# A change to a kernel

A Trainium2 kernel in raw Bass. Each change is traced through the code before it is run; then its result is given, and at the end why.

## The inputs

The reference program's inputs, by name, type and shape:

~~~text
x: float32 [64, 64, 256]
cond_1024: float32 [64, 256]
L0_cond_Wx: float32 [256, 1024]
L0_cond_Wh: float32 [256, 1024]
L0_cond_b: float32 [1024]
L0_ffn_w_gate: float32 [768, 256]
L0_ffn_w_up: float32 [768, 256]
L0_ffn_w_down: float32 [256, 768]
L1_cond_Wx: float32 [256, 256]
L1_cond_Wh: float32 [256, 256]
L1_cond_b: float32 [256]
L1_ffn_router_w: float32 [256, 8]
L1_ffn_router_b: float32 [8]
L1_ffn_sw1: float32 [256, 512]
L1_ffn_sb1: float32 [512]
L1_ffn_sw2: float32 [512, 256]
L1_ffn_sb2: float32 [256]
L1_ffn_rw1: float32 [8, 256, 512]
L1_ffn_rb1: float32 [8, 512]
L1_ffn_rw2: float32 [8, 512, 256]
L1_ffn_rb2: float32 [8, 256]
~~~

## The kernel

This version passes the check below. Parts that the changes do not touch are left out, as marked.

~~~python
from contextlib import ExitStack
import concourse.bass as bass
from concourse import mybir
ALU = mybir.AluOpType
ACT = mybir.ActivationFunctionType
AX = mybir.AxisListType
F32 = mybir.dt.float32
F16 = mybir.dt.float16
I16 = mybir.dt.int16
U16 = mybir.dt.uint16
I32 = mybir.dt.int32
U32 = mybir.dt.uint32
ds = bass.ds
P = 128
N = 64
T = 64
D = 256
KD = D // P
SC = KD * N
TILES = T // 2
GATES = 4 * D
I0 = 768
IT = I0 // P
H1 = 512
HT = H1 // P
E = 8
SLOTS = E + 1
SUPERS = 8
SUPER_T = T // SUPERS
GROUP = 3
CH = 4
PAIRS = TILES // 2
NEXT = ((0, 1), (2, 3), (4,), (5,))
BLOCK = 1024
BLOCKS = CH * IT
WBLK = 32
PIECES = 3 * I0 // P
QMAX = 32767.0
TINY = 1e-12
WS = 256.0
BIAS_SLOTS0 = GATES // P
BIAS_SLOTS1 = D // P
GATE_ORDER = [0, 1, 2, 3, 6, 7, 4, 5]
EARLY_FILLS = 4
REGION = T * N
TOP_K = 2
HALVES = 2
UROWS = HALVES * P
UNITS = T * N * TOP_K // UROWS + E
DUMMY = E
ROW = 2 * D + 2 * 2 * SLOTS
W_AT = D
DST_AT = D + SLOTS
RING = 4
NOWHERE = 1.0e6
K_DST, K_LANE, K_BASE, K_UNIT = 0, TILES, TILES + HALVES, TILES + HALVES + E
K_COLS = K_UNIT + UNITS
def mixed_layers(nc, a, rows_dram, pairs_dram, out):
    with ExitStack() as ctx:
        def sb(name, shape, dt):
            return ctx.enter_context(nc.sbuf_tensor(name, shape, dt))
        def sem(name):
            return ctx.enter_context(nc.semaphore(name))
        ps = ctx.enter_context(nc.psum_tensor("ps", [P, 8, 512], F32))
        big = sb("big", [P, BLOCKS * BLOCK], F32)
        big16 = big[:, :].bitcast(F16)
        xn = sb("xn", [P, TILES, D], F32)
# ... lines 68 to 71 left out
        wt_h = sb("wt_h", [P, PIECES, D], F16)
        wt_l = sb("wt_l", [P, PIECES, D], F16)
# ... lines 74 to 77 left out
        tmp = sb("tmp", [P, 4096], F32)
# ... lines 79 to 104 left out
        before = sb("before", [P, E, E], F32)
        rank = sb("rank", [P, 4, E], F32)
        consts = sb("shape_consts", [P, K_COLS], F32)
        ident16 = sb("ident16", [P, P], F16)
# ... lines 109 to 122 left out
        cmp_b = tmp[:, 3840:4096].rearrange("p (t e j) -> p t e j", e=E, j=E)
        def part(start, cols):
            return big[:, start:start + cols]
        wx_h = part(0, 1024).bitcast(F16)
# ... lines 127 to 138 left out
        hb = part(14720, 2 * SC).bitcast(F16).rearrange("p (s h c) -> p s h c", s=2, h=2)
        xt = part(14976, 512).bitcast(F16).rearrange("p (s h c) -> p s h c", s=2, h=2)
        wd = part(15488, 512)
        w16 = part(16000, 256).bitcast(I16)
        hs = part(16384, T * SC)
        tmp_i = tmp[:, :].bitcast(I16)
        tmp_u = tmp[:, :].bitcast(U16)
        qb = [tmp_i[:, i * BLOCK:(i + 1) * BLOCK] for i in range(2)]
        sq = [tmp_u[:, (2 + i) * BLOCK:(3 + i) * BLOCK] for i in range(2)]
        x2h = [tmp[:, 2048 + 256 * i:2304 + 256 * i].bitcast(F16) for i in range(2)]
        x2l = [tmp[:, 2560 + 256 * i:2816 + 256 * i].bitcast(F16) for i in range(2)]
        xs = tmp[:, 1024:2048].rearrange("p (c d) -> p c d", c=4)
        stage = tmp[:, 0:2048].rearrange("p (m c) -> p m c", m=2)
        hf = [tmp[:, 2048 + 512 * i:2560 + 512 * i] for i in range(2)]
        EXP = 4096
        H1_AT = SLOTS * EXP
        def h1(part_, ht):
            at = H1_AT + part_ * 2048 + ht * 512
            return big16[:, at:at + 512]
        rows = wt_h[:, :, :].rearrange("p q c -> p (q c)")[:, 0:4 * ROW].rearrange("p (t c) -> p t c", c=ROW)
# ... lines 159 to 174 left out
        XT = 2 * KD * UROWS
        xrt = [xl[:, u * XT:(u + 1) * XT] for u in range(2)]
        H = HT * UROWS
# ... lines 178 to 200 left out
        xq_int, xq_hi, xq_lo = sem("xq_int"), sem("xq_hi"), sem("xq_lo")
        pair_done, pair_free_v, pair_free_a = sem("pair_done"), sem("pair_free_v"), sem("pair_free_a")
# ... lines 203 to 206 left out
        o_int, o_hi, o_lo = sem("o_int"), sem("o_hi"), sem("o_lo")
        down, x2_new, x2_hi, x2_lo, x2_tr, x2_out = (
            sem(s) for s in ("down", "x2_new", "x2_hi", "x2_lo", "x2_tr", "x2_out"))
# ... lines 210 to 227 left out
        CONSTS = 6 + (2 + BIAS_SLOTS0 - 1 + 2) + (2 + BIAS_SLOTS1 - 1 + 2) + 2 + 4
        PREP0 = 15
        PREP1 = PREP0 + 6
        ROUTE_STEPS = 18
        TABLE_STEPS = 17
        (C_SH, C_IH, C_U, C_SG, C_IG, C_SGH, C_SG16, C_S2, C_F2, C_SU, C_ISU, C_FU, C_S3, C_F3, C_OUT,
         C_T1, C_T2, C_T3, C_T4, C_R) = range(20)
        def col(c):
            return sc[:, c:c + 1]
# ... lines 237 to 289 left out
            def load(i, u):
                tile = sp.value_load(unit_i[0:1, 1, ds(i, 1)], min_val=0, max_val=E * REGION // UROWS + DUMMY - 1)
                sp.dma_start(xr[u].bitcast(I16), rows_dram.rearrange("(a h p) c -> p a h c", h=HALVES, p=P)[
                    :, ds(tile, 1), :, :].rearrange("p a h c -> p (a h) c")).then_inc(u_load[u], 16)
            def refill(g, u):
                sp.wait_ge(u_dst, RING * g + u - RING + 1)
                load(RING * g + u, u)
# ... lines 297 to 321 left out
        def _(pool):
            n = 0
            def step(ins):
                nonlocal n
                n += 1
                ins.then_inc(const_step, 1)
                pool.wait_ge(const_step, n)
# ... lines 329 to 358 left out
            for slot in range(2):
                pool.tensor_copy(xs[:, slot, :], xn[:, slot, :]).then_inc(x_staged, 1)
            pool.wait_ge(d_x1, 32)
            with pool.Fori(1, TILES // 2) as i:
                for slot in range(2):
                    pool.wait_ge(x_tr, 2 * i + slot - 1)
                    pool.tensor_copy(xs[:, slot, :], xn[:, ds(2 * i + slot, 1), :].rearrange("p a c -> p (a c)")
                                     ).then_inc(x_staged, 1)
            pool.wait_ge(down, PAIRS)
            pool.memset(empty[:, :], 0.0).then_inc(empty_made, 1)
            pool.wait_ge(empty_made, 1)
# ... lines 370 to 374 left out
            def to_rows(src, index, done):
                pool.indirect_dma_start(rows_dram[:, :], bass.IndirectOffsetOnAxis(index, 0), src, None,
                                        bounds_check=E * REGION - 1, oob_is_err=False).then_inc(done, 16)
# ... lines 378 to 400 left out
        def _(pe):
# ... lines 402 to 406 left out
            def x_transpose(j, slot):
                pe.wait_ge(x_staged, j + 1)
                for k in range(KD):
                    mm = pe.transpose(ps[:, 4 + slot, k * P:(k + 1) * P], xs[:, slot, k * P:(k + 1) * P], ident[:, :])
                mm.then_inc(x_tr, 1)
            def gate_ps(u, s):
                return ps[:, u, s * N:(s + 1) * N] if s < 6 else ps[:, 2 + u, (s - 6) * N:(s - 5) * N]
            def x_part(u, slot, wait):
                if wait is not None:
                    pe.wait_ge(xt_lo, wait)
                pe.matmul(ps[:, u, 0:6 * N], brow0, sel0[:, 0:6 * N], start=True, stop=False, skip_group_check=True)
# ... lines 418 to 465 left out
            with pe.Fori(PIECES // 2, T // 4 - 1) as i:
                lstm_turn(i, False, False)
            lstm_turn(T // 4 - 1, False, True)
            def spread(n):
                pe.wait_ge(m_col, n + 1)
                pe.transpose(ps[0:1, 7, 0:P], colmax[:, n:n + 1], ident[:, :]).then_inc(m_row, 1)
                pe.wait_ge(m_top, n + 1)
                pe.matmul(ps[:, 7, 256 + n:257 + n], ones_row[:, :], top[:, n:n + 1],
                          start=True, stop=True).then_inc(m_all, 1)
            def ffn_pass(first_piece, *free):
                with pe.Fori(0, CH) as cc:
                    for it in range(IT):
                        for s, base in free:
                            pe.wait_ge(s, base + 1 + IT * cc + it)
                        piece = first_piece + it
                        for half in range(2):
                            o = ps[:, 2 * (it % 3) + half, :]
                            r = [v[:, :, ds(16 * cc + 8 * half, 8), :] for v in (xh_v, xl_v)]
                            n = 0
                            for k in range(KD):
                                for w, x in ((wt_h, 0), (wt_l, 0), (wt_h, 1)):
                                    mm = pe.matmul(o, w[:, piece, k * P:(k + 1) * P], r[x][:, k, :, :],
                                                   start=n == 0, stop=n == 5)
                                    n += 1
                        mm.then_inc(pair_done, 1)
            spread(0)
            pe.wait_ge(wt_lo_done, PIECES // 2)
            pe.wait_ge(xq_lo, 8)
            ffn_pass(0, (pair_free_a, 0))
            spread(1)
            pe.wait_ge(pair_free_a, 3 + BLOCKS)
            ffn_pass(IT, (pair_free_v, 0))
            spread(2)
            spread(3)
            pe.wait_ge(pair_free_v, 3 + BLOCKS)
            ffn_pass(IT, (pair_free_a, BLOCKS))
            spread(4)
            def down_turn(cc, first):
                for j in range(4):
                    n = 4 * cc + j
                    if not (first and j < 2):
                        pe.wait_ge(x2_new, n - 1)
                    for h in range(2):
                        i = 0
                        for it in range(IT):
                            if j == 0 and h == 0:
                                pe.wait_ge(o_lo, IT * cc + it + 1)
                            pieces = slice(2 * IT + it // 2, 2 * IT + it // 2 + I0 // D + 1, I0 // D)
                            cols = slice((it % 2) * P, (it % 2 + 1) * P)
                            for w, x in ((wt_h, 0), (wt_l, 0), (wt_h, 1)):
                                at = (IT * cc + it) * 2 * BLOCK + x * BLOCK + (2 * j + h) * P
                                mm = pe.matmul(ps[:, j % 2, h * D:(h + 1) * D], big16[:, ds(at, P)], w[:, pieces, cols],
                                               start=i == 0 and h == 0, stop=i == 3 * IT - 1, skip_group_check=True)
                                i += 1
                    mm.then_inc(down, 1)
                    if not (first and j == 0):
                        x2_transpose(n - 1, (j - 1) % 2, first and j < 3)
            def x2_transpose(n, b, no_wait):
                pe.wait_ge(x2_lo, n + 1)
                if not no_wait:
                    pe.wait_ge(x2_out, n - 1)
                for part_, v in enumerate((x2h[b], x2l[b])):
                    for k in range(KD):
                        for h in range(2):
                            at = part_ * 512 + k * 2 * P + h * P
                            mm = pe.transpose(ps[:, 2 + b, :].bitcast(F16)[:, at:at + P],
                                              v[:, h * D + k * P:h * D + (k + 1) * P], ident16[:, :])
                mm.then_inc(x2_tr, 1)
            down_turn(0, True)
            with pe.Fori(1, CH) as cc:
                down_turn(cc, False)
            x2_transpose(PAIRS - 1, (PAIRS - 1) % 2, False)
            pe.wait_ge(d_moe_small, 64)
            pe.transpose(ps[:, 7, 0:SLOTS * HT], b1_n[:, :], ident[0:SLOTS * HT, 0:SLOTS * HT]).then_inc(b1_tr, 1)
            pe.wait_ge(x2_out, PAIRS)
            def rnn_step(t, first=False):
                if not first:
                    pe.wait_ge(r_hi, t)
                pe.matmul(ps[:, 6, 0:SC], brow1[:, :], sel1[:, :], start=True, stop=False, skip_group_check=True)
                def products(wh, wl, hi, lo, last):
                    for low in (0, 1):
                        for o in range(KD):
                            for k in range(KD):
                                cols = slice(k * D + o * P, k * D + (o + 1) * P)
                                for w in ((wh,) if low else (wh, wl)):
                                    mm = pe.matmul(ps[:, 6, o * N:(o + 1) * N], w[:, cols], (lo if low else hi)(k),
                                                   start=False, stop=last and low == 1, skip_group_check=True)
                    return mm
                def at(v, when):
                    return lambda k: v[:, ds(k * T * N + when * N, N)]
# ... lines 556 to 567 left out
                def rnn(r):
                    if with_rnn:
                        rnn_step(SUPER_T * c + SUPER_T + r)
                def tokens(v, tt, k):
                    return v[:, ds(k * T * N + (SUPER_T * c + 2 * tt) * N, P)]
# ... lines 573 to 651 left out
            def expert(i):
                return pe.value_load(unit_i[0:1, 0, ds(i, 1)], min_val=0, max_val=E)
            def unit_transpose(i, g, u):
                pe.wait_ge(u_load[u], 16 * g + 16)
                if not (isinstance(i, int) and i < 2):
                    pe.wait_ge(u_xt, i - 1)
                for part_ in range(2):
                    for k in range(KD):
                        for h in range(HALVES):
                            at = ((part_ * KD + k) * HALVES + h) * P
                            mm = pe.transpose(ps[:, 4 + u % 2, :].bitcast(F16)[:, at:at + P],
                                              xr[u][:, h, (part_ * KD + k) * P:(part_ * KD + k + 1) * P], ident16[:, :])
                mm.then_inc(u_tr, 1)
# ... lines 665 to 697 left out
            def units(g, last):
                now = expert(RING * g)
                for u in range(RING):
                    i = RING * g + u
                    if not (last and u + 2 >= RING):
                        unit_transpose(i + 2, g + (u + 2) // RING, (u + 2) % RING)
                    if not (last and u + 1 >= RING):
                        then = expert(i + 1)
                        unit_up(i + 1, (u + 1) % RING, then)
                    unit_down(i, u, now)
                    now = then
# ... lines 709 to 713 left out
        def _(act):
# ... lines 715 to 717 left out
            def x_high(n, slot):
                act.wait_ge(x_tr, n)
                act.activation(xt[:, slot, 0, :], ps[:, 4 + slot, 0:KD * P], ACT.Copy).then_inc(xt_hi, 1)
            def lstm_step(t, u):
                act.wait_ge(ifg_done, t + 1)
                act.activation(tg[:, 0:6 * N], ps[:, u, 0:6 * N], ACT.Tanh, scale=1 / WS).then_inc(ifg_tanh, 1)
                act.wait_ge(o_done, t + 1)
                act.activation(tg[:, 6 * N:8 * N], ps[:, 2 + u, 0:2 * N], ACT.Tanh, scale=1 / WS).then_inc(o_tanh, 1)
                act.wait_ge(c_done, t + 1)
                act.activation(tc, cstate[:, 0:SC], ACT.Tanh, scale=0.5).then_inc(c_tanh, 1)
            def lstm_turn(i, weights, last):
                for r in range(4):
                    lstm_step(4 * i + r, r % 2)
                    if r == 0:
                        x_high(2 * i + 2, 1)
                    if r == 2 and not last:
                        x_high(2 * i + 3, 0)
                if weights:
                    act.wait_ge(w_tr, i + 1)
                    act.activation(wt_h[:, ds(2 * i, 2), :], ps[:, 6, :].rearrange("p (q c) -> p q c", q=2), ACT.Copy,
                                   scale=WS).then_inc(wt_hi_done, 1)
# ... lines 739 to 745 left out
            for c in range(8):
                if c >= 2:
                    act.wait_ge(xq_lo, c - 1)
                act.activation(qb[c % 2], hs[:, c * BLOCK:(c + 1) * BLOCK], ACT.Copy, scale=col(C_IH)).then_inc(xq_int, 1)
            def pair(it):
                return ps[:, 2 * (it % 3):2 * (it % 3) + 2, :].rearrange("p b c -> p (b c)")
            def blk(p):
                return big[:, ds(p * BLOCK, BLOCK)]
            act.wait_ge(m_step, 4)
            act.wait_ge(xq_lo, 8)
            act.wait_ge(prep_v, PREP1)
            with act.Fori(0, CH) as cc:
                for it in range(IT):
                    act.wait_ge(pair_done, IT * cc + it + 1)
                    act.activation(blk(IT * cc + it), pair(it), ACT.Copy, scale=col(C_U)).then_inc(pair_free_a, 1)
            act.wait_ge(m_step, 9)
            act.wait_ge(pair_free_a, 3 + BLOCKS)
            with act.Fori(0, CH) as cc:
                for it in range(IT):
                    p = IT * cc + it
                    act.wait_ge(gated, p + 1)
                    act.activation(qb[it % 2], blk(p), ACT.Copy, scale=col(C_IG)).then_inc(gate_q, 1)
                    act.wait_ge(m_step, 8)
                    act.wait_ge(gate_q, p + 1)
                    act.activation(blk(p), qb[it % 2], ACT.Tanh, scale=col(C_SGH)).then_inc(gate_t, 1)
                    act.wait_ge(m_step, 8)
                    act.wait_ge(gate_t, p + 1)
                    act.activation(sq[it % 2], blk(p), ACT.Copy, bias=32768.0, scale=32768.0).then_inc(gate_s, 1)
            act.wait_ge(m_step, 18)
            with act.Fori(0, CH) as cc:
                for it in range(IT):
                    p = IT * cc + it
                    act.wait_ge(pair_done, 2 * BLOCKS + p + 1)
                    act.wait_ge(prod, p + 1)
                    act.activation(qb[it % 2], pair(it), ACT.Copy, scale=col(C_FU)).then_inc(pair_free_a, 1)
                    act.activation(tmp_i[:, (2 + it % 2) * BLOCK:(3 + it % 2) * BLOCK], blk(p), ACT.Copy,
                                   scale=col(C_F2)).then_inc(gated_q, 1)
            act.wait_ge(m_step, 23)
            def o_integers(p, it, first):
                if not first:
                    act.wait_ge(o_lo, p - 1)
                act.activation(qb[it % 2], blk(p), ACT.Copy, scale=col(C_F3)).then_inc(o_int, 1)
            def x2_high(n, b, first):
                act.wait_ge(x2_new, n + 1)
                if not first:
                    act.wait_ge(x2_tr, n - 1)
                act.activation(x2h[b], xn[:, ds(2 * n, 2), :].rearrange("p t c -> p (t c)"), ACT.Copy).then_inc(x2_hi, 1)
            def x2_transposed(n, b):
                act.wait_ge(x2_tr, n + 1)
                for part_, v in enumerate((xh, xl)):
                    ins = act.activation(v[:, :].rearrange("p (k c) -> p k c", k=KD)[:, :, ds(2 * n * P, 2 * P)],
                                         ps[:, 2 + b, :].bitcast(F16)[:, part_ * 512:(part_ + 1) * 512].rearrange(
                                             "p (k c) -> p k c", k=KD), ACT.Copy)
                ins.then_inc(x2_out, 1)
            def down_turn(cc, first, last):
                for j in range(4):
                    n = 4 * cc + j
                    x2_high(n, j % 2, first and j < 2)
                    if not last:
                        for it in NEXT[j]:
                            o_integers(IT * cc + IT + it, it, False)
                    if not (first and j == 0):
                        x2_transposed(n - 1, (j - 1) % 2)
            for it in range(IT):
                o_integers(it, it, it < 2)
            down_turn(0, True, False)
            with act.Fori(1, CH - 1) as cc:
                down_turn(cc, False, False)
            down_turn(CH - 1, False, True)
            x2_transposed(PAIRS - 1, (PAIRS - 1) % 2)
            act.wait_ge(b1_tr, 1)
            act.activation(b1_t[:, :], ps[:, 7, 0:SLOTS * HT], ACT.Copy).then_inc(b1_ready, 1)
            act.wait_ge(b1_ready, 1)
            def rnn_tanh(t):
                act.wait_ge(r_sum, t + 1)
                act.activation(hr[:, :], ps[:, 6, 0:SC], ACT.Tanh, scale=1 / WS).then_inc(r_tanh, 1)
            def expert_high(q, e, m):
                act.wait_ge(d_stage[m], 16 * q + 16)
                act.activation(big16[:, ds(e * EXP + m * 2048, 1024)], stage[:, m, :], ACT.Copy,
                               scale=WS).then_inc(e_hi, 1)
            for q in range(EARLY_FILLS):
                for m in range(2):
                    expert_high(q, (q + E) % SLOTS, m)
                    rnn_tanh(2 * q + m)
            def superchunk(c, with_rnn, with_fill):
                def rnn(r):
                    if with_rnn:
                        rnn_tanh(SUPER_T * c + SUPER_T + r)
                act.wait_ge(route_z, c + 1)
                act.activation(ee[:, :, :], zz[:, :, :], ACT.Exp).then_inc(route_e, 1)
                for ht in range(HT):
                    act.wait_ge(up1, 4 * c + ht + 1)
                    act.wait_ge(split_lo, 4 * c + ht + 1)
                    act.activation(hf[ht % 2], ps[:, ht, :], ACT.Gelu, scale=1 / WS,
                                   bias=b1_t[:, HT * E + ht:HT * E + ht + 1]).then_inc(gelu, 1)
                    rnn(ht)
                rnn(4)
                for b in range(2):
                    act.wait_ge(row_ps, 2 * c + b + 1)
                    act.wait_ge(d_rows, 16 + 128 * c)
                    act.activation(rows[:, 2 * b:2 * b + 2, 0:2 * D],
                                   ps[:, b, :].bitcast(F16).rearrange("p (t c) -> p t c", t=2),
                                   ACT.Copy).then_inc(row_copied, 1)
                    if with_fill:
                        expert_high(c + EARLY_FILLS, c + EARLY_FILLS - 1, b)
                    rnn(5 + b)
                rnn(7)
            act.wait_ge(x2_out, PAIRS)
            with act.Fori(0, SLOTS - EARLY_FILLS) as c:
                superchunk(c, True, True)
# ... lines 856 to 860 left out
            def unit_xt(i, u):
                act.wait_ge(u_tr, i + 1)
                if not (isinstance(i, int) and i < 2):
                    act.wait_ge(u_up, 2 * i - 2)
                act.activation(xrt[u % 2], ps[:, 4 + u % 2, :].bitcast(F16), ACT.Copy).then_inc(u_xt, 1)
            def unit_gelu(i, u):
                e = act.value_load(unit_i[0:1, 0, ds(i, 1)], min_val=0, max_val=E)
                for b in range(2):
                    act.wait_ge(u_up, 2 * i + b + 1)
                    if not (isinstance(i, int) and i < 2):
                        act.wait_ge(u_lo, 2 * i - 3 + b)
                    for ht in (2 * b, 2 * b + 1):
                        ins = act.activation(hfr[u % 2][:, ht * UROWS:(ht + 1) * UROWS],
                                             ps[:, 2 * (u % 2) + b, (ht % 2) * UROWS:(ht % 2 + 1) * UROWS], ACT.Gelu,
                                             scale=1 / WS, bias=b1_t[:, ds(HT * e + ht, 1)])
                    ins.then_inc(u_gelu, 1)
# ... lines 877 to 879 left out
            def units(g, last):
                for u in range(RING):
                    i = RING * g + u
                    if not (last and u + 2 >= RING):
                        unit_xt(i + 2, (u + 2) % RING)
                    if not (last and u + 1 >= RING):
                        unit_gelu(i + 1, (u + 1) % RING)
# ... lines 887 to 891 left out
        def _(dve):
# ... lines 893 to 899 left out
            def prep(ins):
                nonlocal n_prep
                n_prep += 1
                ins.then_inc(prep_v, 1)
            def split(hi, lo, src, scale):
                prep(dve.tensor_scalar(hi, src, scale, None, ALU.mult))
                dve.wait_ge(prep_v, n_prep)
                prep(dve.scalar_tensor_tensor(out=lo, in0=src, scalar=scale, in1=hi, op0=ALU.mult, op1=ALU.subtract))
            prep(dve.memset(cstate[:, 0:SC], 0.0))
            dve.wait_ge(cond_t, 1)
            c0 = ps[:, 6, 0:SC]
            dve.tensor_scalar(hb[:, 0, 0, :], c0, 2.0, None, ALU.mult).then_inc(h_hi, 1)
            dve.wait_ge(h_hi, 1)
            dve.scalar_tensor_tensor(out=hb[:, 0, 1, :], in0=c0, scalar=2.0, in1=hb[:, 0, 0, :],
                                     op0=ALU.mult, op1=ALU.subtract).then_inc(h_lo, 1)
            def x_low(n, slot):
                dve.wait_ge(xt_hi, n)
                dve.tensor_tensor(xt[:, slot, 1, :], ps[:, 4 + slot, 0:KD * P], xt[:, slot, 0, :],
                                  ALU.subtract).then_inc(xt_lo, 1)
            split(r0[:, 0, :], r0[:, 1, :], c0, 1.0)
            x_low(1, 0)
# ... lines 921 to 933 left out
            def lstm_step(t, u):
# ... lines 935 to 951 left out
                dve.wait_ge(h_hi, t + 2)
                dve.tensor_tensor(hb[:, 1 - u, 1, :], h, hi, ALU.subtract).then_inc(h_lo, 1)
                dve.tensor_reduce(maxes[:, 0, ds(t, 1)], h, AX.X, ALU.max, apply_absolute_value=True).then_inc(hmax_done, 1)
            def lstm_turn(i, weights, last):
# ... lines 956 to 980 left out
                if weights:
                    dve.wait_ge(wt_hi_done, i + 1)
                    dve.scalar_tensor_tensor(out=wt_l[:, ds(2 * i, 2), :],
                                             in0=ps[:, 6, :].rearrange("p (q c) -> p q c", q=2), scalar=WS,
                                             in1=wt_h[:, ds(2 * i, 2), :], op0=ALU.mult,
                                             op1=ALU.subtract).then_inc(wt_lo_done, 1)
            dve.wait_ge(d_ffn, 48)
            with dve.Fori(0, PIECES // 2) as i:
# ... lines 989 to 991 left out
            lstm_turn(T // 4 - 1, False, True)
            def greatest(n, row, cols):
                dve.tensor_reduce(colmax[:, n:n + 1], maxes[:, row, 0:cols], AX.X, ALU.max).then_inc(m_col, 1)
                dve.wait_ge(m_row, n + 1)
                dve.tensor_reduce(top[:, n:n + 1], ps[0:1, 7, 0:P], AX.X, ALU.max).then_inc(m_top, 1)
                dve.wait_ge(m_all, n + 1)
                return ps[:, 7, 256 + n:257 + n]
            n_step = 0
            def mstep(ins):
                nonlocal n_step
                n_step += 1
                ins.then_inc(m_step, 1)
                dve.wait_ge(m_step, n_step)
# ... lines 1005 to 1011 left out
            for c in range(8):
# ... lines 1013 to 1016 left out
                dve.wait_ge(xq_hi, c + 1)
                dve.tensor_tensor(lo, q, hi, ALU.subtract).then_inc(xq_lo, 1)
            dve.wait_ge(d_rnn, 64)
            split(rx_h[:, :], rx_l[:, :], rx_raw, WS)
# ... lines 1021 to 1026 left out
            def pair(it):
                return ps[:, 2 * (it % 3):2 * (it % 3) + 2, :].rearrange("p b c -> p (b c)")
            def blk(p):
                return big[:, ds(p * BLOCK, BLOCK)]
            def abs_max(out_, in_):
                return dve.tensor_reduce(out_, in_, AX.X, ALU.max, apply_absolute_value=True)
            with dve.Fori(0, CH) as cc:
                for it in range(IT):
                    dve.wait_ge(pair_free_a, 3 + IT * cc + it + 1)
                    abs_max(maxes[:, 1, ds(IT * cc + it, 1)], blk(IT * cc + it)).then_inc(gate_max, 1)
            dve.wait_ge(gate_max, BLOCKS)
            m = greatest(1, 1, BLOCKS)
            mstep(dve.tensor_scalar(col(C_T1), m, 1 / QMAX, None, ALU.mult))
# ... lines 1040 to 1044 left out
            with dve.Fori(0, CH) as cc:
                for it in range(IT):
                    p = IT * cc + it
                    dve.wait_ge(pair_done, BLOCKS + p + 1)
                    abs_max(maxes[:, 2, ds(p, 1)], pair(it)).then_inc(pair_free_v, 1)
                    dve.wait_ge(gate_s, p + 1)
                    dve.tensor_tensor(blk(p), qb[it % 2], sq[it % 2], ALU.mult).then_inc(gated, 1)
                    dve.wait_ge(gated, p + 3)
                    abs_max(maxes[:, 3, ds(p, 1)], blk(p)).then_inc(gated_max, 1)
            dve.wait_ge(pair_free_v, 3 + BLOCKS)
            dve.wait_ge(gated_max, BLOCKS)
            m = greatest(2, 2, BLOCKS)
            mstep(dve.tensor_scalar(col(C_T1), m, col(C_U), 1 / QMAX, ALU.mult, ALU.mult))
# ... lines 1058 to 1067 left out
            with dve.Fori(0, CH) as cc:
                for it in range(IT):
                    p = IT * cc + it
                    dve.wait_ge(gated_q, p + 1)
                    dve.wait_ge(pair_free_a, 3 + BLOCKS + p + 1)
                    dve.tensor_tensor(blk(p), qb[it % 2], tmp_i[:, (2 + it % 2) * BLOCK:(3 + it % 2) * BLOCK],
                                      ALU.mult).then_inc(prod, 1)
                    dve.wait_ge(prod, p + 3)
                    abs_max(maxes[:, 1, ds(p, 1)], blk(p)).then_inc(prod_max, 1)
            dve.wait_ge(prod_max, BLOCKS)
            m = greatest(4, 1, BLOCKS)
            mstep(dve.tensor_scalar(col(C_T1), m, col(C_T4), 1 / QMAX, ALU.mult, ALU.mult))
# ... lines 1080 to 1084 left out
            def o_split(p, it):
                dve.wait_ge(o_int, p + 1)
                hi = big16[:, ds(p * 2 * BLOCK, BLOCK)]
                lo = big16[:, ds(p * 2 * BLOCK + BLOCK, BLOCK)]
                dve.tensor_copy(hi, qb[it % 2]).then_inc(o_hi, 1)
                dve.wait_ge(o_hi, p + 1)
                dve.tensor_tensor(lo, qb[it % 2], hi, ALU.subtract).then_inc(o_lo, 1)
            def down_turn(cc, first, last):
                for j in range(4):
                    n = 4 * cc + j
                    tiles = xn[:, ds(2 * n, 2), :].rearrange("p t c -> p (t c)")
                    dve.wait_ge(down, n + 1)
                    dve.scalar_tensor_tensor(out=tiles, in0=ps[:, j % 2, :], scalar=col(C_OUT), in1=tiles,
                                             op0=ALU.mult, op1=ALU.add).then_inc(x2_new, 1)
                    dve.wait_ge(x2_hi, n + 1)
                    dve.tensor_tensor(x2l[j % 2], tiles, x2h[j % 2], ALU.subtract).then_inc(x2_lo, 1)
                    if not last:
                        for it in NEXT[j]:
                            o_split(IT * cc + IT + it, it)
            for it in range(IT):
                o_split(it, it)
            down_turn(0, True, False)
            with dve.Fori(1, CH - 1) as cc:
                down_turn(cc, False, False)
            down_turn(CH - 1, False, True)
            def rnn_split(t):
                dve.wait_ge(r_tanh, t + 1)
                hi, lo = (v[:, :, ds(t, 1), :].rearrange("p k a n -> p k (a n)") for v in (xh_v, xl_v))
                new = hr[:, :].rearrange("p (k n) -> p k n", k=KD)
                dve.tensor_copy(hi, new).then_inc(r_hi, 1)
                dve.wait_ge(r_hi, t + 1)
                dve.tensor_tensor(lo, new, hi, ALU.subtract).then_inc(r_lo, 1)
            def expert_low(q, e, m):
                dve.wait_ge(e_hi, 2 * q + m + 1)
                at = e * EXP + m * 2048
                dve.scalar_tensor_tensor(out=big16[:, ds(at + 1024, 1024)], in0=stage[:, m, :], scalar=WS,
                                         in1=big16[:, ds(at, 1024)], op0=ALU.mult,
                                         op1=ALU.subtract).then_inc(e_lo, 1)
            for q in range(EARLY_FILLS):
                for m in range(2):
                    expert_low(q, (q + E) % SLOTS, m)
                    rnn_split(2 * q + m)
            dve.wait_ge(d_const, 16)
            dve.tensor_copy(carry[:, 0, :], consts[:, K_BASE:K_BASE + E]).then_inc(carried, 1)
            def over_e(v):
                return v.unsqueeze(2).broadcast_to([P, 4, E])
            def superchunk(c, with_rnn, with_fill):
                k = 0
                def link(ins):
                    nonlocal k
                    k += 1
                    ins.then_inc(route_step, 1)
                    dve.wait_ge(route_step, ROUTE_STEPS * c + k)
                def rnn(r):
                    if with_rnn:
                        rnn_split(SUPER_T * c + SUPER_T + r)
                def hidden(ht):
                    dve.wait_ge(gelu, 4 + 4 * c + ht + 1)
                    dve.tensor_copy(h1(0, ht), hf[ht % 2]).then_inc(split_hi, 1)
                    dve.wait_ge(split_hi, 4 * c + ht + 1)
                    dve.tensor_tensor(h1(1, ht), hf[ht % 2], h1(0, ht), ALU.subtract).then_inc(split_lo, 1)
                lv = ps[:, 7, 0:4 * E].rearrange("p (t e) -> p t e", e=E)
                dve.wait_ge(route, c + 1)
# ... lines 1148 to 1150 left out
                link(dve.tensor_reduce(mrow[:, 0:4], lg[:, :, :], AX.X, ALU.max))
                dve.tensor_tensor(zz[:, :, :], lg[:, :, :], over_e(mrow[:, 0:4]), ALU.subtract).then_inc(route_z, 1)
                mine = lg[:, :, :].unsqueeze(3).broadcast_to([P, 4, E, E])
                other = lg[:, :, :].unsqueeze(2).broadcast_to([P, 4, E, E])
# ... lines 1155 to 1164 left out
                link(dve.tensor_reduce(rank[:, :, :], cmp_b[:, :, :, :], AX.X, ALU.add))
                dve.tensor_scalar(chosen[:, :, :], rank[:, :, :], float(TOP_K), None, ALU.is_lt).then_inc(route_c, 1)
                dve.wait_ge(route_e, c + 1)
                link(dve.tensor_reduce(mrow[:, 4:8], ee[:, :, :], AX.X, ALU.add))
# ... lines 1169 to 1196 left out
                dve.wait_ge(w9_tr, c + 1)
                dve.tensor_scalar(w9t[:, :], ps[0:SLOTS, 7, :], WS, None, ALU.mult).then_inc(w9t_done, 1)
                if with_fill:
                    expert_low(c + EARLY_FILLS, c + EARLY_FILLS - 1, 0)
# ... lines 1201 to 1203 left out
                def add_shared(b):
                    dve.wait_ge(down1, 2 * c + b + 1)
                    tiles = xn[:, ds(4 * c + 2 * b, 2), :].rearrange("p t c -> p (t c)")
                    dve.scalar_tensor_tensor(out=tiles, in0=ps[:, 4 + b, :], scalar=1 / WS, in1=tiles,
                                             op0=ALU.mult, op1=ALU.add).then_inc(added, 1)
# ... lines 1209 to 1214 left out
                assert k == ROUTE_STEPS, k
            dve.wait_ge(x2_out, PAIRS)
            with dve.Fori(0, SLOTS - EARLY_FILLS) as c:
                superchunk(c, True, True)
# ... lines 1219 to 1222 left out
            def row(ins):
                nonlocal k
                k += 1
                ins.then_inc(table, 1)
                dve.wait_ge(table, k)
# ... lines 1228 to 1256 left out
            def unit_split(i, u):
                for b in range(2):
                    n = 2 * i + b
                    cols = slice(b * 512, (b + 1) * 512)
                    dve.wait_ge(u_gelu, n + 1)
                    if b == 0 and not (isinstance(i, int) and i < 2):
                        dve.wait_ge(u_down, i - 1)
                    hi, lo = h1r[u % 2][:, 0:H][:, cols], h1r[u % 2][:, H:2 * H][:, cols]
                    dve.tensor_copy(hi, hfr[u % 2][:, cols]).then_inc(u_hi, 1)
                    dve.wait_ge(u_hi, n + 1)
                    dve.tensor_tensor(lo, hfr[u % 2][:, cols], hi, ALU.subtract).then_inc(u_lo, 1)
            def unit_result(i, g, u):
                e = dve.value_load(unit_i[0:1, 0, ds(i, 1)], min_val=0, max_val=E)
                dve.wait_ge(u_down, i + 1)
                if not (isinstance(g, int) and g == 0):
                    dve.wait_ge(u_out[u], 16 * HALVES * g)
                for h in range(HALVES):
                    ins = dve.tensor_scalar(yr[u][:, h * D:(h + 1) * D], ps[:, 6 + u % 2, h * D:(h + 1) * D],
                                            xr32[u][:, h, ds(W_AT + e, 1)], None, ALU.mult)
                ins.then_inc(u_y, 1)
                dve.tensor_copy(dst_i[:, HALVES * u:HALVES * (u + 1)],
                                xr32[u][:, :, ds(DST_AT + e, 1)].rearrange("p h a -> p (h a)")).then_inc(u_dst, 1)
            unit_split(0, 0)
            def units(g, last):
                for u in range(RING):
                    i = RING * g + u
                    if not (last and u + 1 >= RING):
                        unit_split(i + 1, (u + 1) % RING)
                    unit_result(i, g, u)
# ... lines 1286 to 1295 left out
_INS = ['x', 'cond_1024', 'L0_cond_Wx', 'L0_cond_Wh', 'L0_cond_b', 'L0_ffn_w_gate', 'L0_ffn_w_up', 'L0_ffn_w_down',
        'L1_cond_Wx', 'L1_cond_Wh', 'L1_cond_b', 'L1_ffn_router_w', 'L1_ffn_router_b', 'L1_ffn_sw1', 'L1_ffn_sb1',
        'L1_ffn_sw2', 'L1_ffn_sb2', 'L1_ffn_rw1', 'L1_ffn_rb1', 'L1_ffn_rw2', 'L1_ffn_rb2']
def kernel(**inputs):
# ... lines 1300 to 1305 left out
    for name in _INS:
        v = _np.ascontiguousarray(inputs[name])
        arrays[f"in_{name}"] = v
        args[name] = nc.dram_tensor(f"in_{name}", v.shape, _mybir.dt.from_np(v.dtype), kind="ExternalInput").ap()
# ... lines 1310 to 1316 left out
    args["consts"] = nc.dram_tensor("consts", k.shape, F32, kind="ExternalInput").ap()
    rows = nc.dram_tensor("rows", (E * REGION + DUMMY * UROWS, ROW), I16, kind="Internal").ap()
    pairs = nc.dram_tensor("pairs", (TOP_K * T * N, D), F32, kind="Internal").ap()
    out = nc.dram_tensor("out_0", (N, T, D), F32, kind="ExternalOutput").ap()
# ... lines 1321 to 1324 left out
~~~

## The check

Each version is built for the chip and then run in the instruction-level simulator with its race detector on. The run must end, and the outputs must be finite and agree with the reference within bounds. A version can fail by a data race, a semaphore race, a deadlock, NaN or inf, wrong values, a read of memory that it has not written, or a refusal by the build. The simulator fills memory that was never written with NaN and refuses most reads of bytes that still belong to an earlier tile. The race detector takes semaphore waits and drains, with what follows from them, as order. Queue order serves between TensorE's matmuls and transposes, except in the row-tile case below; on another engine it does not order a compute instruction's write after an earlier compute instruction's read, whatever the distance. It also counts as data races, when nothing orders them, two engines on one PSUM bank and 32-partition quadrant, reads included; two matmuls from different row tiles of one tiling mode into one bank and quadrant; and two Pool instructions in which different Q7 cores both read or both write the same 16 partitions, the cores being counted from each operand's start partition. A wait on an engine's compute instruction covers its earlier compute instructions. Most reads of SBUF or PSUM bytes last written under another tensor's name are refused, padding included.

## Change 1, to the kernel above

~~~diff
--- before.py
+++ after.py
@@ -145,8 +145,8 @@
         tmp_u = tmp[:, :].bitcast(U16)
         qb = [tmp_i[:, i * BLOCK:(i + 1) * BLOCK] for i in range(2)]
         sq = [tmp_u[:, (2 + i) * BLOCK:(3 + i) * BLOCK] for i in range(2)]
-        x2h = [tmp[:, 2048 + 256 * i:2304 + 256 * i].bitcast(F16) for i in range(2)]
-        x2l = [tmp[:, 2560 + 256 * i:2816 + 256 * i].bitcast(F16) for i in range(2)]
+        x2h = [tmp[:, 2048 + 512 * i:2304 + 512 * i].bitcast(F16) for i in range(4)]
+        x2l = [tmp[:, 2304 + 512 * i:2560 + 512 * i].bitcast(F16) for i in range(4)]
         xs = tmp[:, 1024:2048].rearrange("p (c d) -> p c d", c=4)
         stage = tmp[:, 0:2048].rearrange("p (m c) -> p m c", m=2)
         hf = [tmp[:, 2048 + 512 * i:2560 + 512 * i] for i in range(2)]
@@ -472,8 +472,10 @@
                 pe.wait_ge(m_top, n + 1)
                 pe.matmul(ps[:, 7, 256 + n:257 + n], ones_row[:, :], top[:, n:n + 1],
                           start=True, stop=True).then_inc(m_all, 1)
-            def ffn_pass(first_piece, *free):
-                with pe.Fori(0, CH) as cc:
+            def ffn_pass(first_piece, *free, maxima=(), chunk_ready=None):
+                def chunk(cc, first):
+                    if chunk_ready is not None:
+                        pe.wait_ge(chunk_ready, 2 * cc + 2)
                     for it in range(IT):
                         for s, base in free:
                             pe.wait_ge(s, base + 1 + IT * cc + it)
@@ -488,53 +490,61 @@
                                                    start=n == 0, stop=n == 5)
                                     n += 1
                         mm.then_inc(pair_done, 1)
+                        if first and it == 2:
+                            for m in maxima:
+                                spread(m)
+                chunk(0, True)
+                with pe.Fori(1, CH) as cc:
+                    chunk(cc, False)
             spread(0)
             pe.wait_ge(wt_lo_done, PIECES // 2)
-            pe.wait_ge(xq_lo, 8)
-            ffn_pass(0, (pair_free_a, 0))
-            spread(1)
-            pe.wait_ge(pair_free_a, 3 + BLOCKS)
-            ffn_pass(IT, (pair_free_v, 0))
-            spread(2)
-            spread(3)
-            pe.wait_ge(pair_free_v, 3 + BLOCKS)
-            ffn_pass(IT, (pair_free_a, BLOCKS))
+            ffn_pass(0, (pair_free_a, 0), chunk_ready=xq_lo)
+            ffn_pass(IT, (pair_free_v, 0), (pair_free_a, BLOCKS), maxima=(1,))
+            ffn_pass(IT, (pair_free_a, BLOCKS), (pair_free_v, BLOCKS), maxima=(2, 3))
             spread(4)
+            def down_products(cc, j, it):
+                pieces = slice(2 * IT + it // 2, 2 * IT + it // 2 + I0 // D + 1, I0 // D)
+                cols = slice((it % 2) * P, (it % 2 + 1) * P)
+                for h in range(2):
+                    for w, x in ((wt_h, 0), (wt_l, 0), (wt_h, 1)):
+                        at = (IT * cc + it) * 2 * BLOCK + x * BLOCK + (2 * j + h) * P
+                        mm = pe.matmul(ps[:, j, h * D:(h + 1) * D], big16[:, ds(at, P)], w[:, pieces, cols],
+                                       start=it == 0 and h == 0 and w is wt_h and x == 0,
+                                       stop=it == IT - 1 and x == 1, skip_group_check=True)
+                return mm
+            def x2_transpose(n, j, first):
+                pe.wait_ge(x2_lo, n + 1)
+                if not (first and j < 2):
+                    pe.wait_ge(x2_out, n - 1)
+                for part_, v in enumerate((x2h[j], x2l[j])):
+                    for k in range(KD):
+                        for h in range(2):
+                            at = part_ * 512 + k * 2 * P + h * P
+                            mm = pe.transpose(ps[:, 4 + j % 2, :].bitcast(F16)[:, at:at + P],
+                                              v[:, h * D + k * P:h * D + (k + 1) * P], ident16[:, :])
+                mm.then_inc(x2_tr, 1)
             def down_turn(cc, first):
                 for j in range(4):
                     n = 4 * cc + j
-                    if not (first and j < 2):
-                        pe.wait_ge(x2_new, n - 1)
-                    for h in range(2):
-                        i = 0
-                        for it in range(IT):
-                            if j == 0 and h == 0:
-                                pe.wait_ge(o_lo, IT * cc + it + 1)
-                            pieces = slice(2 * IT + it // 2, 2 * IT + it // 2 + I0 // D + 1, I0 // D)
-                            cols = slice((it % 2) * P, (it % 2 + 1) * P)
-                            for w, x in ((wt_h, 0), (wt_l, 0), (wt_h, 1)):
-                                at = (IT * cc + it) * 2 * BLOCK + x * BLOCK + (2 * j + h) * P
-                                mm = pe.matmul(ps[:, j % 2, h * D:(h + 1) * D], big16[:, ds(at, P)], w[:, pieces, cols],
-                                               start=i == 0 and h == 0, stop=i == 3 * IT - 1, skip_group_check=True)
-                                i += 1
+                    pe.wait_ge(x2_new, n - 3)
+                    for it in range(IT):
+                        if j == 0:
+                            pe.wait_ge(o_lo, IT * cc + it + 1)
+                        mm = down_products(cc, j, it)
                     mm.then_inc(down, 1)
-                    if not (first and j == 0):
-                        x2_transpose(n - 1, (j - 1) % 2, first and j < 3)
-            def x2_transpose(n, b, no_wait):
-                pe.wait_ge(x2_lo, n + 1)
-                if not no_wait:
-                    pe.wait_ge(x2_out, n - 1)
-                for part_, v in enumerate((x2h[b], x2l[b])):
-                    for k in range(KD):
-                        for h in range(2):
-                            at = part_ * 512 + k * 2 * P + h * P
-                            mm = pe.transpose(ps[:, 2 + b, :].bitcast(F16)[:, at:at + P],
-                                              v[:, h * D + k * P:h * D + (k + 1) * P], ident16[:, :])
-                mm.then_inc(x2_tr, 1)
-            down_turn(0, True)
-            with pe.Fori(1, CH) as cc:
+                    x2_transpose(n - 4, j, first)
+            pe.wait_ge(pair_free_a, 3 + 2 * BLOCKS)
+            for it in range(IT):
+                pe.wait_ge(o_lo, it + 1)
+                for j in range(4):
+                    mm = down_products(0, j, it)
+                    if it == IT - 1:
+                        mm.then_inc(down, 1)
+            down_turn(1, True)
+            with pe.Fori(2, CH) as cc:
                 down_turn(cc, False)
-            x2_transpose(PAIRS - 1, (PAIRS - 1) % 2, False)
+            for j in range(4):
+                x2_transpose(PAIRS - 4 + j, j, False)
             pe.wait_ge(d_moe_small, 64)
             pe.transpose(ps[:, 7, 0:SLOTS * HT], b1_n[:, :], ident[0:SLOTS * HT, 0:SLOTS * HT]).then_inc(b1_tr, 1)
             pe.wait_ge(x2_out, PAIRS)
@@ -785,34 +795,35 @@
                 if not first:
                     act.wait_ge(o_lo, p - 1)
                 act.activation(qb[it % 2], blk(p), ACT.Copy, scale=col(C_F3)).then_inc(o_int, 1)
-            def x2_high(n, b, first):
+            def x2_high(n, j, first):
                 act.wait_ge(x2_new, n + 1)
                 if not first:
-                    act.wait_ge(x2_tr, n - 1)
-                act.activation(x2h[b], xn[:, ds(2 * n, 2), :].rearrange("p t c -> p (t c)"), ACT.Copy).then_inc(x2_hi, 1)
-            def x2_transposed(n, b):
+                    act.wait_ge(x2_tr, n - 3)
+                act.activation(x2h[j], xn[:, ds(2 * n, 2), :].rearrange("p t c -> p (t c)"), ACT.Copy).then_inc(x2_hi, 1)
+            def x2_transposed(n, j):
                 act.wait_ge(x2_tr, n + 1)
                 for part_, v in enumerate((xh, xl)):
                     ins = act.activation(v[:, :].rearrange("p (k c) -> p k c", k=KD)[:, :, ds(2 * n * P, 2 * P)],
-                                         ps[:, 2 + b, :].bitcast(F16)[:, part_ * 512:(part_ + 1) * 512].rearrange(
+                                         ps[:, 4 + j % 2, :].bitcast(F16)[:, part_ * 512:(part_ + 1) * 512].rearrange(
                                              "p (k c) -> p k c", k=KD), ACT.Copy)
                 ins.then_inc(x2_out, 1)
             def down_turn(cc, first, last):
                 for j in range(4):
                     n = 4 * cc + j
-                    x2_high(n, j % 2, first and j < 2)
+                    x2_high(n, j, first)
                     if not last:
                         for it in NEXT[j]:
                             o_integers(IT * cc + IT + it, it, False)
-                    if not (first and j == 0):
-                        x2_transposed(n - 1, (j - 1) % 2)
+                    if not first:
+                        x2_transposed(n - 4, j)
             for it in range(IT):
                 o_integers(it, it, it < 2)
             down_turn(0, True, False)
             with act.Fori(1, CH - 1) as cc:
                 down_turn(cc, False, False)
             down_turn(CH - 1, False, True)
-            x2_transposed(PAIRS - 1, (PAIRS - 1) % 2)
+            for j in range(4):
+                x2_transposed(PAIRS - 4 + j, j)
             act.wait_ge(b1_tr, 1)
             act.activation(b1_t[:, :], ps[:, 7, 0:SLOTS * HT], ACT.Copy).then_inc(b1_ready, 1)
             act.wait_ge(b1_ready, 1)
@@ -825,8 +836,8 @@
                                scale=WS).then_inc(e_hi, 1)
             for q in range(EARLY_FILLS):
                 for m in range(2):
+                    rnn_tanh(2 * q + m)
                     expert_high(q, (q + E) % SLOTS, m)
-                    rnn_tanh(2 * q + m)
             def superchunk(c, with_rnn, with_fill):
                 def rnn(r):
                     if with_rnn:
@@ -1094,10 +1105,10 @@
                     n = 4 * cc + j
                     tiles = xn[:, ds(2 * n, 2), :].rearrange("p t c -> p (t c)")
                     dve.wait_ge(down, n + 1)
-                    dve.scalar_tensor_tensor(out=tiles, in0=ps[:, j % 2, :], scalar=col(C_OUT), in1=tiles,
+                    dve.scalar_tensor_tensor(out=tiles, in0=ps[:, j, :], scalar=col(C_OUT), in1=tiles,
                                              op0=ALU.mult, op1=ALU.add).then_inc(x2_new, 1)
                     dve.wait_ge(x2_hi, n + 1)
-                    dve.tensor_tensor(x2l[j % 2], tiles, x2h[j % 2], ALU.subtract).then_inc(x2_lo, 1)
+                    dve.tensor_tensor(x2l[j], tiles, x2h[j], ALU.subtract).then_inc(x2_lo, 1)
                     if not last:
                         for it in NEXT[j]:
                             o_split(IT * cc + IT + it, it)
@@ -1122,8 +1133,8 @@
                                          op1=ALU.subtract).then_inc(e_lo, 1)
             for q in range(EARLY_FILLS):
                 for m in range(2):
+                    rnn_split(2 * q + m)
                     expert_low(q, (q + E) % SLOTS, m)
-                    rnn_split(2 * q + m)
             dve.wait_ge(d_const, 16)
             dve.tensor_copy(carry[:, 0, :], consts[:, K_BASE:K_BASE + E]).then_inc(carried, 1)
             def over_e(v):
~~~

### Trace

1. The hunks, in order.
 - `x2h`, `x2l`: four buffers each instead of two, at `tmp` columns 2048 to 4095 (pair i at 2048 + 512i and 2304 + 512i).
 - `ffn_pass`: body becomes `chunk(cc, first)`, with a `chunk_ready` wait of `2 * cc + 2`; the loop over `free` is unchanged.
 - After `it == 2` of chunk 0, the `maxima` spreads run; chunk 0 is peeled. Pass 1 loses `xq_lo >= 8`. Passes 2 and 3 lose their full-drain waits and get two `free` entries each.
 - PE down stage: `down_products` into banks 0 to 3, transposes into banks 4 and 5, lagging by four pairs; chunk 0 runs `it` outermost.
 - ACT: `x2_high` waits `x2_tr >= n - 3`; `x2_transposed` reads banks 4 and 5 and lags by four.
 - ACT and DVE early fills: the rnn part moves in front of the expert part.
 - DVE down stage: reads bank `j`, writes `x2l[j]`.

2. Buffers. `x2h[0]` is 2048:2304, `x2l[0]` 2304:2560, and `x2l[3]` 3840:4096, the last column of `tmp`. `qb` covers fp32 columns 0:1024 and `sq` 1024:2048, so neither meets them. Does `cmp_b` at 3840:4096 collide with `x2l[3]`? It is DVE scratch of `superchunk`, behind `dve.wait_ge(x2_out, PAIRS)`, which follows every transpose. `hf` at 2048:3072 is behind the same wait on ACT. Closed for the printed views.

3. Pass 1, `chunk_ready=xq_lo`. Chunk cc reads time steps 16cc to 16cc + 15; each of the eight quantising blocks is 1024 columns of `hs`, eight steps of SC = 128. Chunk 0 needs `xq_lo >= 2`, chunk 3 needs 8. Could ACT overwrite `hs` (columns 16384 on) by `blk` before it is quantised? ACT still has `act.wait_ge(xq_lo, 8)` before its drain loop. The code around the DVE writes is partly left out (lines 1013 to 1016); nothing printed contradicts the counts.

4. Pass 1, `pair_free_a`. PE needs `pair_free_a >= 1 + p` at p = 0..23. The DVE wait `pair_free_a, 3 + IT * cc + it + 1` guards its read of `blk(p)`, written by the ACT instruction that increments it, so the count before ACT's first drain is 3: one credit for each of three bank pairs. p = 0..2 use the credits; p = 3 needs 4, one drain; p = 23 needs 24, 21 drains. After 24 drains the value is 27. ACT's own `act.wait_ge(pair_free_a, 3 + BLOCKS)` names the same 27.

5. Pass 2, `(pair_free_v, 0), (pair_free_a, BLOCKS)`, through `pe.wait_ge(s, base + 1 + IT * cc + it)`.
 - p = 0: `pair_free_v >= 1`, `pair_free_a >= 25`: blocks 0 to 21 drained, and block 21 used pair 0. Correct reuse.
 - p = 1: 2 and 26, block 22. p = 2: 3 and 27, block 23.
 - p = 3: `pair_free_v >= 4` and `pair_free_a >= 28`.
 Before p = 3, `spread(1)` runs. DVE reaches `greatest(1, ...)` once `gate_max` is 24, which pass 1's 24 drains give, so `m_col` 2 and `m_top` 2 arrive and this spread does not block.

6. Question: who raises `pair_free_a` to 28 while PE stands at p = 3 of pass 2? In pass 2, `pair_free_v` is raised by DVE's `abs_max(maxes[:, 2, ds(p, 1)], pair(it)).then_inc(pair_free_v, 1)`. ACT's pass-2 loop increments `gate_q`, `gate_t` and `gate_s` only. The next printed increment of `pair_free_a` is ACT's third loop, `act.activation(qb[it % 2], pair(it), ACT.Copy, scale=col(C_FU)).then_inc(pair_free_a, 1)`, which stands behind `act.wait_ge(pair_done, 2 * BLOCKS + p + 1)`, that is 49 for its first trip.
 PE has made 24 + 3 = 27 increments of `pair_done` by then. It needs `pair_free_a` 28 to make the 28th, and ACT needs 49 before making `pair_free_a` 28.

7. Could a left-out line supply the increment? The third-pass DVE wait `pair_free_a, 3 + BLOCKS + p + 1` is 28 at p = 0 and orders DVE's read of `qb[0]` after ACT's write of it. In the version that passes, an additional increment between pass 1 and pass 3 would let that wait pass one drain early. The new PE wait `pair_free_a, 3 + 2 * BLOCKS` = 51 also counts 3 + 24 + 24. So 27 stays the maximum during pass 2.

8. The other engines at that point. DVE finishes p = 0, 1, 2 of its pass-2 loop (`pair_done` 25, 26, 27), then waits at `pair_done, BLOCKS + p + 1` = 28. ACT's pass-2 loop waits on `gated`, `m_step` and its own counters; it can run ahead only as far as `gated` lets it, and `gated` comes from DVE, which is stopped. DVE never leaves, so ACT never enters its third loop. PE, DVE and ACT wait for ever. In the old code pass 2 named only `pair_free_v` in the per-block wait, and the whole drain was the single `pe.wait_ge(pair_free_a, 3 + BLOCKS)`, satisfiable at 27.

9. Pass 3 has the mirrored form: `(pair_free_v, BLOCKS)` at p = 3 asks for `pair_free_v >= 28`, while the DVE loop of pass 2 ends at 27 (`dve.wait_ge(pair_free_v, 3 + BLOCKS)`). DVE's third loop increments `prod` and `prod_max`, not `pair_free_v`. It would stop too, if reached.

10. Down stage, briefly. Bank reuse: n = 4 writes bank 0 after `x2_new >= 1`, the DVE read for n = 0. Banks 0 to 5 are free of pass 3 by the wait for 51. Within a bank, the single `start` is at `it == 0`, `h == 0`, first product; the h = 1 columns then find their bits clear and overwrite, the first idiom the Trainium skill gives for groups sharing a bank and quadrant. Buffers: n = 4 overwrites `x2h[0]` after `x2_tr >= 1`, and `x2l[0]` after `x2_hi >= 5`, which follows that. Transpose n = 2 into bank 4 waits `x2_out >= 1`; the last, n = 15, waits 14. No cycle shows there: ACT's `x2_high(4)` needs `x2_tr` 1, and PE's `x2_transpose(0)` needs only `x2_lo` 1.

11. Early fills. ACT and DVE both move the rnn part first, in the same order: `rnn_tanh(0)` then `expert_high`, `rnn_split(0)` then `expert_low`. The handshake `r_sum`, `r_tanh`, `r_hi` does not pass through `e_hi` or `e_lo` on printed lines; `rnn_step` is partly left out. No finding.

12. Weighing. Passes 1 and the first three blocks of pass 2 are ordered by printed waits, so no earlier fault is established. At p = 3 of pass 2, PE waits for a value that only work behind its own progress can produce, on every schedule. The forecast is a hang with PE at `pair_free_a >= 28`, DVE at `pair_done >= 28` and ACT short of its third loop.

Verdict before the run: it deadlocks (chance of passing: 3 in 100).

### Result

The version deadlocked.

~~~text
DeadlockException: Deadlock detected!
simulate(): machine quiescent with 32 timeline(s) still parked — deadlock:
  core 0 I-12066: parked on SemWait { wait: SyncWait { sync_type: semaphore, id: 149, ant_name: Some("gated"), wait_mode: sem_ge_reg, wait_value: None, wait_reg: Some("Activation_tmp_7740") }, receive_overhead_ns: 4 }
  core 0 I-12213: parked on SemWait { wait: SyncWait { sync_type: semaphore, id: 142, ant_name: Some("pair_done"), wait_mode: sem_ge_reg, wait_value: None, wait_reg: Some("DVE_tmp_9643") }, receive_overhead_ns: 11 }
  core 0 I-2188: parked on SemWait { wait: SyncWait { sync_type: semaphore, id: 144, ant_name: Some("pair_free_a"), wait_mode: sem_ge_imm, wait_value: Some(28), wait_reg: None }, receive_overhead_ns: 29 }
  core 0 I-479: parked on SemWait { wait: SyncWait { sync_type: semaphore, id: 158, ant_name: Some("down"), wait_mode: sem_ge_imm, wait_value: Some(16), wait_reg: None }, receive_overhead_ns: 35 }
  core 0 I-481: parked 
~~~

## Trying a fix

Steps 6 to 8 found this fault: the park on `pair_free_a` 28 is PE at p = 3 of pass 2; the `DVE_tmp_9643` wait on `pair_done` and the `Activation_tmp_7740` wait on `gated` follow. Step 9's `pair_free_v` 28 needs the same cure. The message is cut after I-481.

~~~diff
--- before.py
+++ after.py
@@ -478,5 +478,5 @@
                         pe.wait_ge(chunk_ready, 2 * cc + 2)
                     for it in range(IT):
-                        for s, base in free:
+                        for s, base in (free if first and it < 3 else free[:1]):
                             pe.wait_ge(s, base + 1 + IT * cc + it)
                         piece = first_piece + it
~~~

The previous pass's counter is now asked only for 25, 26 and 27, covering the last uses of the three bank pairs; from p = 3 the current pass's counter protects reuse. The spreads keep their place. Printed down-stage counts close without a cycle. The remaining risk is what the hang hid, mainly left-out users of `tmp` columns 3072 to 4095, or left-out `rnn_step` lines, meeting the four `x2h` and `x2l` buffers or the reordered early fills. Chance of passing: 83 in 100.

The patched version passed the check.

The run confirms that the count of 28 was the fault and that nothing behind it fails in the simulator; the patched version was not run on a chip. The patch cures both passes, since the loop stands in the shared `ffn_pass`, but pass 3 was not tested alone. It adds no order that the bank pairs do not need and gives up no part of the change. The forecast's risks at left-out lines did not show.

## Why change 1 failed

The rule comes from the code: a wait needs increments that can happen without the waiting engine's further progress. A chip would hang too: the Trainium skill's page on debugging hangs names unsatisfiable semaphore waits as a usual cause.

Before the change, one full-drain wait before each later pass protected the bank pairs, and inside a pass only that pass's own counter was asked.

The trace in hindsight. The verdict was right, by the true cause, and step 6 decided it.

Step 10 overstates: "needs only `x2_lo` 1". That is the wait inside `x2_transpose`, but PE first passes the n = 4 products, which wait for `x2_new` 1 and `o_lo` 7 to 12.

Step 9's second fault stood in the failing version, was never reached, and is absent from the patched version. Steps 3, 7 and 11 lean partly on left-out lines; the passing run settles the down stage and early fills for the simulator.

To carry over. When a full-drain wait is folded into a per-block wait, compute the wait's value at the first block beyond the buffer credits and find who can raise the semaphore that far without the waiting engine moving.
